# A change to a kernel

A Trainium2 kernel in raw Bass. Each change is traced through the code before it is run; then its result is given, and at the end why.

## The inputs

From the reference program:

~~~python
kernel_name = 'mk_xattn_ffn_d4_seqx_r4_9c0a28'
~~~

The reference program's inputs, by name, type and shape:

~~~text
x: float32 [2, 1024, 256]
ctx_512: float32 [2, 77, 128]
L0_xattn_Wq: float32 [256, 256]
L0_xattn_bq: float32 [256]
L0_xattn_Wk: float32 [128, 256]
L0_xattn_bk: float32 [256]
L0_xattn_Wv: float32 [128, 256]
L0_xattn_bv: float32 [256]
L0_xattn_Wo: float32 [256, 256]
L0_xattn_bo: float32 [256]
L0_ffn_router_indices: int32 [512, 2]
L0_ffn_routing_weights: float32 [512, 8]
L0_ffn_gate_up_proj: float32 [8, 256, 512]
L0_ffn_gate_up_proj_bias: float32 [8, 512]
L0_ffn_down_proj: float32 [8, 256, 256]
L0_ffn_down_proj_bias: float32 [8, 256]
L1_xattn_ln1_g: float32 [256]
L1_xattn_ln1_b: float32 [256]
L1_xattn_ln2_g: float32 [256]
L1_xattn_ln2_b: float32 [256]
L1_xattn_a1_wq: float32 [16, 256, 32]
L1_xattn_a1_wk: float32 [16, 256, 32]
L1_xattn_a1_wv: float32 [16, 256, 32]
L1_xattn_a1_li1_w: float32 [512, 256]
L1_xattn_a1_li1_b: float32 [256]
L1_xattn_a1_lnx_g: float32 [256]
L1_xattn_a1_lnx_b: float32 [256]
L1_xattn_a1_lny_g: float32 [256]
L1_xattn_a1_lny_b: float32 [256]
L1_xattn_a1_ln3_g: float32 [256]
L1_xattn_a1_ln3_b: float32 [256]
L1_xattn_a1_li2_w: float32 [256, 1024]
L1_xattn_a1_li2_b: float32 [1024]
L1_xattn_a1_li3_w: float32 [1024, 256]
L1_xattn_a1_li3_b: float32 [256]
L1_xattn_a2_wq: float32 [16, 256, 32]
L1_xattn_a2_wk: float32 [16, 128, 32]
L1_xattn_a2_wv: float32 [16, 128, 32]
L1_xattn_a2_li1_w: float32 [512, 256]
L1_xattn_a2_li1_b: float32 [256]
L1_xattn_a2_lnx_g: float32 [256]
L1_xattn_a2_lnx_b: float32 [256]
L1_xattn_a2_lny_g: float32 [128]
L1_xattn_a2_lny_b: float32 [128]
L1_xattn_a2_ln3_g: float32 [256]
L1_xattn_a2_ln3_b: float32 [256]
L1_xattn_a2_li2_w: float32 [256, 1024]
L1_xattn_a2_li2_b: float32 [1024]
L1_xattn_a2_li3_w: float32 [1024, 256]
L1_xattn_a2_li3_b: float32 [256]
L1_ffn_w_g: float32 [256, 8]
L1_ffn_c_fc: float32 [8, 256, 1024]
L1_ffn_c_proj: float32 [8, 1024, 256]
L2_xattn_Wq: float32 [256, 256]
L2_xattn_Wkv: float32 [512, 128]
L2_xattn_Wo: float32 [256, 256]
L2_ffn_wqkv: float32 [2, 256, 1536]
L2_ffn_q_scale: float32 [2, 64]
L2_ffn_k_scale: float32 [2, 64]
L2_ffn_wo: float32 [2, 512, 256]
L2_ffn_ln_g: float32 [2, 256]
L2_ffn_ln_b: float32 [2, 256]
L2_ffn_w1: float32 [2, 256, 1364]
L2_ffn_b1: float32 [2, 1364]
L2_ffn_w2: float32 [2, 682, 256]
L2_ffn_b2: float32 [2, 256]
L3_xattn_Wq: float32 [256, 256]
L3_xattn_bq: float32 [256]
L3_xattn_Wk: float32 [128, 256]
L3_xattn_bk: float32 [256]
L3_xattn_Wv: float32 [128, 256]
L3_xattn_bv: float32 [256]
L3_ffn_wg: float32 [256, 8]
L3_ffn_w1: float32 [8, 256, 1024]
L3_ffn_b1: float32 [8, 1024]
L3_ffn_w2: float32 [8, 1024, 256]
L3_ffn_b2: float32 [8, 256]
~~~

## The kernel

This version passes the check below. Parts that the changes do not touch are left out, as marked.

~~~python
from contextlib import ExitStack, contextmanager
import numpy as np
import concourse.bass as bass
from concourse import mybir
F32 = mybir.dt.float32
F32R = mybir.dt.float32r
BF16 = mybir.dt.bfloat16
I32 = mybir.dt.int32
U32 = mybir.dt.uint32
ALU = mybir.AluOpType
ACT = mybir.ActivationFunctionType
AX = mybir.AxisListType
P = 128
# ... lines 14 to 18 left out
D = 256
KD = D // P
# ... lines 21 to 30 left out
def after(n):
    return n + START
# ... lines 33 to 35 left out
def stage(nc, *names):
    with ExitStack() as held:
        sems = [held.enter_context(nc.semaphore(n)) for n in names]
        if sems:
            with nc.Block() as opening:
                @opening.sync
                def _(sp):
                    for s in sems:
                        sp.sem_clear(s)
                        sp.sem_inc(s, START)
        with nc.Block() as block:
            yield (block, *sems)
# ... lines 48 to 58 left out
def build_constants(nc, k, cols_dram, ctx_dram, x_dram):
    with stage(nc, "x_loaded", "vectors_loaded", "ctx_loaded", "pool_step", "ctx_turned", "ctx_copied", "ones_set") as (
# ... lines 61 to 113 left out
def row_norms(dve, step, src, norm, first, n):
# ... lines 115 to 117 left out
    before = step.n
    for u in range(n):
        ins = dve.bn_stats(stats[:, :, u], src[:, first + u, :])
# ... lines 121 to 126 left out
    step(dve.tensor_scalar(var, var, 1.0 / src.shape[2], EPS, ALU.mult, ALU.add))
# ... lines 128 to 135 left out
def normalise_group(dve, g, xn, src, norm, turned, normed):
    for u in range(GT):
# ... lines 138 to 140 left out
        if norm is None:
            dve.tensor_copy(xn[:, u, :], src[:, t, :]).then_inc(normed, 1)
        else:
            dve.tensor_scalar(xn[:, u, :], src[:, t, :], mean_of(norm, t), rstd_of(norm, t),
                              ALU.subtract, ALU.mult).then_inc(normed, 1)
def first_group(dve, norm_step, xn, src, norm, turned, normed, meanwhile=None):
    step = Chain(dve, norm_step)
    row_norms(dve, step, src, norm, 0, GT)
    normalise_group(dve, 0, xn, src, norm, turned, normed)
    if meanwhile is not None:
        meanwhile()
    row_norms(dve, step, src, norm, GT, T - GT)
# ... lines 153 to 165 left out
def copy_group(act, g, xT, psT, gains, turned, copied, xT_read, reads):
    for q in range(2):
# ... lines 168 to 171 left out
        for dst, gain in zip(xT, gains):
            out = dst[:, :, q * 2 * P:(q + 1) * 2 * P].rearrange("p c (u n) -> p c u n", n=P)
            if gain is None:
                act.activation(out, turned_pair, ACT.Copy).then_inc(copied, 1)
# ... lines 176 to 180 left out
def low_part(eng, low, whole, high):
    return eng.tensor_tensor(low, whole, high.bitcast(F32), ALU.subtract)
# ... lines 183 to 187 left out
def ffn(nc, k, src, acc, w1, w2, gain, b1, b2row, glu=False):
    F = w2.shape[0]
    blocks = [(f, min(P, F - f)) for f in range(0, F, P)]
    NB = len(blocks)
# ... lines 192 to 194 left out
    with ExitStack() as held:
        sb = tiles(nc, held)
        w1s, w1h, w1l = (sb(n, [P, KD, w1.shape[1]], t) for n, t in (("w1s", F32), ("w1h", F32R), ("w1l", F32R)))
        w2s, w2h, w2l = (sb(n, [P, NB, D], t) for n, t in (("w2s", F32), ("w2h", F32R), ("w2l", F32R)))
# ... lines 199 to 212 left out
        with stage(nc, "w1_loaded", "w2_loaded", "w_high", "w1_split", "w2_split", "normed", "turned", "copied", "x_high", "x_split",
                   "h_ready", "h_done", "h_high", "h_split", "gate_done", "y_ready", "y_added", "norm_step",
                   "bias_added") as (
                block, w1_loaded, w2_loaded, w_high, w1_split, w2_split, normed, turned, copied, x_high, x_split,
                h_ready, h_done, h_high, h_split, gate_done, y_ready, y_added, norm_step, bias_added):
            @block.sync
            def _(sp):
                sp.dma_start(w1s[:, :, :], w1.rearrange("(c p) f -> p c f", p=P)).then_inc(w1_loaded, 16)
                sp.dma_start(w2s[:, 0:full, :],
                             w2[0:full * P, :].rearrange("(c p) f -> p c f", p=P)).then_inc(w2_loaded, 16)
                if rest:
                    sp.dma_start(w2s[0:rest, full, :], w2[full * P:F, :]).then_inc(w2_loaded, 16)
# ... lines 225 to 227 left out
            def _(pe):
                def first_layer(out, j, f, m, at):
# ... lines 230 to 232 left out
                    mm.then_inc(h_ready, 1)
# ... lines 234 to 243 left out
                def output(g):
                    pe.wait_ge(w2_split, after(NW - 1))
                    pe.wait_ge(h_split, after((g + 1) * NB))
                    for u in range(GT):
# ... lines 248 to 252 left out
                        mm.then_inc(y_ready, 1)
# ... lines 254 to 262 left out
            def _(act):
                hidden = 2 * NB if glu else NB
                def body(g, last):
                    for j, (f, m) in enumerate(blocks):
                        if not glu:
                            act.wait_ge(h_ready, after(g * NB + (j + 1)))
# ... lines 269 to 271 left out
                        else:
                            act.wait_ge(h_ready, after(g * 2 * NB + (2 * j + 1)))
# ... lines 274 to 276 left out
                    if not last:
                        copy_group(act, g + 1, [xT], psT, [gain], turned, copied, h_ready, hidden)
                act.wait_ge(w1_loaded, after(16))
                act.activation(w1h[:, :, :], w1s[:, :, :], ACT.Copy).then_inc(w_high, 1)
                copy_group(act, 0, [xT], psT, [gain], turned, copied, h_ready, hidden)
                act.wait_ge(w2_loaded, after(w2_all))
                for p, c in w2_places:
                    act.activation(w2h[p, c, :], w2s[p, c, :], ACT.Copy).then_inc(w_high, 1)
                each_group(act, body)
            @block.vector
            def _(dve):
                def split_x(g):
# ... lines 289 to 291 left out
                    low_part(dve, xl[:, :, :], xT[:, :, :], xh[:, :, :]).then_inc(x_split, 1)
                def split_h(g, j, m):
# ... lines 294 to 296 left out
                    low_part(dve, hl[0:m, j, :], hw[0:m, j % RING, :], hh[0:m, j, :]).then_inc(h_split, 1)
                def body(g, last):
                    if not last:
                        normalise_group(dve, g + 1, xn, src, norm, turned, normed)
                    dve.wait_ge(y_ready, after(g * GT))
                    for j, (f, m) in enumerate(blocks):
                        if glu:
                            dve.wait_ge(h_ready, after(g * 2 * NB + (2 * j + 2)))
# ... lines 305 to 312 left out
                    for u in range(GT):
                        t = g * GT + u
                        dve.wait_ge(bias_added, after(T))
                        dve.wait_ge(y_ready, after(g * GT + (u + 1)))
                        dve.tensor_tensor(acc[:, t, :], psY[u % 2], acc[:, t, :], ALU.add).then_inc(y_added, 1)
                def split_w1():
                    dve.wait_ge(w_high, after(1))
                    low_part(dve, w1l[:, :, :], w1s[:, :, :], w1h[:, :, :]).then_inc(w1_split, 1)
                    split_x(0)
                first_group(dve, norm_step, xn, src, norm, turned, normed, split_w1)
                each_group(dve, body)
            @block.gpsimd
            def _(pool):
                for n, (p, c) in enumerate(w2_places):
                    pool.wait_ge(w_high, after(n + 2))
                    low_part(pool, w2l[p, c, :], w2s[p, c, :], w2h[p, c, :]).then_inc(w2_split, 1)
                with pool.Fori(0, T) as t:
                    if acc is src:
                        pool.wait_ge(normed, after(t + 1))
                    pool.tensor_tensor(acc[:, t, :], acc[:, t, :], b2s[:, :], ALU.add).then_inc(bias_added, 1)
def project(nc, k, src, gains, turned_jobs, row_jobs, loads):
    with ExitStack() as held:
        sb = tiles(nc, held)
# ... lines 336 to 345 left out
        with stage(nc, "w_loaded", "normed", "turned", "copied", "feat_ready", "feat_out", "row_ready", "row_out",
                   "norm_step") as (
                block, w_loaded, normed, turned, copied, feat_ready, feat_out, row_ready, row_out, norm_step):
            @block.sync
            def _(sp):
                for dst, weights in loads:
                    sp.dma_start(dst, weights).then_inc(w_loaded, 16)
            @block.tensor
            def _(pe):
# ... lines 355 to 371 left out
                pe.wait_ge(w_loaded, after(16 * len(loads)))
                each_group(pe, body)
            @block.scalar
            def _(act):
                last_read, n = (row_ready, NR) if NR else (feat_ready, NF)
                def body(g, last):
                    for j, (w, a, dst, u, f) in enumerate(rows):
                        act.wait_ge(row_ready, after(g * NR + (j + 1)))
                        act.activation(dst[:, 4 * f:4 * f + 4, bass.ds(g * GT + u, 1), :].rearrange("p a t n -> p (a t) n"),
                                       k.ps[:, 5 + j % RING, :].rearrange("p (a n) -> p a n", a=4),
                                       ACT.Copy).then_inc(row_out, 1)
# ... lines 383 to 387 left out
            def _(dve):
                def body(g, last):
                    if not last:
                        normalise_group(dve, g + 1, xn, src, norm, turned, normed)
# ... lines 392 to 396 left out
                first_group(dve, norm_step, xn, src, norm, turned, normed)
# ... lines 398 to 408 left out
def cross_attention(nc, k, d, srcT, QT, O, wk, wv, bk, bvrow, scale):
# ... lines 410 to 413 left out
    with ExitStack() as held:
        sb = tiles(nc, held)
# ... lines 416 to 418 left out
        with ExitStack() as prep:
# ... lines 420 to 424 left out
            with stage(nc, "wk_loaded", "wv_loaded", "zeroed", "rep_made", "k_ready", "k_out", "v_ready", "v_out") as (
# ... lines 426 to 504 left out
        with stage(nc, "pads_zeroed", "q_staged", "s_ready", "shifted", "exp_done", "pt_ready", "pt_copied",
# ... lines 506 to 561 left out
            def _(act):
# ... lines 563 to 567 left out
                def copy_pt(it, c):
                    act.wait_ge(pt_ready, after(it * IT + (c + 1)))
                    act.wait_ge(o_ready, after(it * IT + (c - 1)))
                    act.activation(pT[:, c % 2, :, :].rearrange("p a n -> p (a n)"),
                                   psPT.rearrange("p a n -> p (a n)")[:, 0:5 * P], ACT.Copy).then_inc(pt_copied, 1)
# ... lines 573 to 612 left out
def out_project(nc, k, O, w, brow, add_to, also=None):
    NB = w.shape[0] // P
    with ExitStack() as held:
        sb = tiles(nc, held)
# ... lines 617 to 620 left out
        with stage(nc, "w_loaded", "o_staged", "turned", "copied", "y_ready", "y_added", "summed") as (
                block, w_loaded, o_staged, turned, copied, y_ready, y_added, summed):
            @block.sync
            def _(sp):
                sp.dma_start(ws[:, :, :], w.rearrange("(c p) f -> p c f", p=P)).then_inc(w_loaded, 16)
                if brow is not None:
                    sp.dma_start(bs[:, :], brow).then_inc(w_loaded, 16)
# ... lines 628 to 636 left out
            def _(pe):
                pe.wait_ge(w_loaded, after(32 if brow is not None else 16))
                with pe.Fori(0, T // 2) as i:
# ... lines 640 to 645 left out
                    for u in range(2):
# ... lines 647 to 653 left out
                        mm.then_inc(y_ready, 1)
            @block.scalar
            def _(act):
                with act.Fori(0, T // 2) as i:
                    act.wait_ge(y_ready, after(2 * i))
                    for u in range(2):
                        act.wait_ge(turned, after(2 * i + (u + 1)))
                        act.activation(OT[:, u, :], k.ps[:, u, 0:NB * P], ACT.Copy).then_inc(copied, 1)
            @block.vector
            def _(dve):
                with dve.Fori(0, T // 2) as i:
                    for u in range(2):
                        t = 2 * i + u
                        dve.wait_ge(y_ready, after(2 * i + (u + 1)))
# ... lines 668 to 676 left out
def normalise_context(nc, k, gain, yT):
    with ExitStack() as held:
        sb = tiles(nc, held)
        norm = sb("norm", [P, 11, BATCH])
        cn = sb("cn", [P, BATCH, IMG])
        with stage(nc, "norm_step", "normed", "turned") as (block, norm_step, normed, turned):
# ... lines 683 to 702 left out
def cross_layer(nc, k, d, src, add_to, also, wq, bq, wk, bk, wv, bvrow, wo, borow, gain, ctxT):
    W = 16 * d
    with ExitStack() as outer:
        O = tiles(nc, outer)("O", [P, W // P, T, P])
        with ExitStack() as held:
            sb = tiles(nc, held)
            QT = sb("QT", [P, W // P, TOK])
            with ExitStack() as front:
                wqs = tiles(nc, front)("wqs", [P, KD, W])
                project(nc, k, src, [gain], [(wqs, 0, QT, bq, 1.0)], [],
# ... lines 713 to 724 left out
def self_attention(nc, k, QT, KT, V):
    QB = TB
    NB = BATCH * (16 // HG)
# ... lines 728 to 730 left out
    UNITS = [(h, q) for h in range(HG) for q in range(QB)]
    NU = len(UNITS)
# ... lines 733 to 736 left out
    with ExitStack() as held:
        sb = tiles(nc, held)
# ... lines 739 to 745 left out
        with stage(nc, "split_done", "even_stacked", "odd_stacked", "s_ready", "max_done", "exp_done", "masked",
# ... lines 747 to 751 left out
            def _(sp):
# ... lines 753 to 761 left out
                with sp.Fori(0, NB - 1) as it:
                    for h in range(2, HG + 2):
                        sp.wait_ge(max_done, after(it * NU + QB * (h - 1)))
                        stack(it, h)
                for h in range(2, HG):
                    sp.wait_ge(s_ready, after((NB - 1) * NU + QB * (h - 1)))
                    stack(NB - 1, h)
            @block.gpsimd
            def _(pool):
                with pool.Fori(0, NB) as it:
                    for n, (h, q) in enumerate(UNITS):
                        pool.wait_ge(exp_done, after(it * NU + (n + 1)))
# ... lines 774 to 776 left out
            def _(pe):
                def scores(it, n):
                    h, q = UNITS[n % NU]
                    if q == 0:
                        pe.wait_ge(stacked[h % 2], after(LOAD * 2 * it + LOAD * (n // QB // 2 + 1)))
                    pe.wait_ge(exp_done, after(it * NU + (n - 1)))
# ... lines 783 to 786 left out
                def turn(it, n):
                    q = UNITS[n][1]
                    pe.wait_ge(masked, after(it * NU + (n + 1)))
                    pe.wait_ge(near_copied, after(it * NU + n))
# ... lines 791 to 800 left out
                def values(it, n):
                    h, q = UNITS[n]
                    pe.wait_ge(near_copied, after(it * NU + (n + 1)))
                    if q < HALF:
                        pe.wait_ge(far_copied, after(it * NW + wide_before(n + 1)))
                    pe.wait_ge(o_done, after(it * NU + (n - 1)))
# ... lines 807 to 810 left out
                def units(it, last):
                    for n in range(NU):
                        if n + 2 < NU or not last:
# ... lines 814 to 817 left out
                    values(it, NU - 1)
# ... lines 819 to 824 left out
            def _(act):
                def exps(it, n):
                    act.wait_ge(max_done, after(it * NU + (n + 1)))
                    act.wait_ge(o_done, after(it * NU + (n - 3)))
# ... lines 829 to 831 left out
                def copy_near(it, n):
                    near = min(HALF, QB - UNITS[n][1]) * P
                    act.wait_ge(o_ready, after(it * NU + (n - 1)))
                    act.wait_ge(near_turned, after(it * NU + (n + 1)))
                    act.activation(pT[:, n % 2, 0:near], k.ps[:, 4, 0:near], ACT.Copy).then_inc(near_copied, 1)
                def units(it, last):
                    for n in range(NU):
                        if n + 1 < NU or not last:
# ... lines 840 to 846 left out
            def _(dve):
                def split(it):
                    for j, src in ((0, QT), (2, KT)):
                        dve.tensor_scalar(parts[:, j, :].bitcast(I32), src[:, bass.ds(it * SEQ, SEQ)].bitcast(I32),
                                          HIGH_PART, None, ALU.bitwise_and).then_inc(split_done, 1)
                    dve.wait_ge(split_done, after(4 * it + 2))
                    for j, src in ((1, QT), (3, KT)):
                        dve.tensor_tensor(parts[:, j, :], src[:, bass.ds(it * SEQ, SEQ)], parts[:, j - 1, :],
                                          ALU.subtract).then_inc(split_done, 1)
                def maxima(it, n):
                    dve.wait_ge(s_ready, after(it * NU + (n + 1)))
                    dve.tensor_reduce(neg[:, n % 2:n % 2 + 1], k.ps[:, 2 * (n % 2):2 * (n % 2) + 2, :], AX.XY,
                                      ALU.max, negate=True).then_inc(max_done, 1)
                def copy_far(it, n):
                    near, far = HALF * P, (HALF - UNITS[n][1]) * P
                    dve.wait_ge(o_ready, after(it * NU + (n - 1)))
                    dve.wait_ge(far_turned, after(it * NW + wide_before(n + 1)))
                    dve.tensor_copy(pT[:, n % 2, near:near + far], k.ps[:, 5, 0:far]).then_inc(far_copied, 1)
                def normal(it, n):
                    h, q = UNITS[n]
                    dve.wait_ge(o_ready, after(it * NU + (n + 1)))
                    dve.reciprocal(inv[:, n % 2:n % 2 + 1], rs[:, n % 4:n % 4 + 1]).then_inc(inverse_done, 1)
                    dve.wait_ge(inverse_done, after(it * NU + (n + 1)))
                    dve.tensor_scalar(QT[:, bass.ds((it * QB + q) * P + h * SH, SH)], k.ps[:, 6 + n % 2, 0:SH],
                                      inv[:, n % 2:n % 2 + 1], None, ALU.mult).then_inc(o_done, 1)
                def units(it, last):
                    for n in range(NU):
                        if n == NU - QB - HALF and not last:
# ... lines 875 to 877 left out
                        if n + 2 < NU or not last:
# ... lines 879 to 883 left out
                    normal(it, NU - 1)
# ... lines 885 to 890 left out
def layer1_attention(nc, k, a):
    with ExitStack() as held:
        sb = tiles(nc, held)
# ... lines 894 to 898 left out
        with ExitStack() as outer:
            QT = tiles(nc, outer)("QT", [P, 4, TOK])
            with ExitStack() as inner:
                sb2 = tiles(nc, inner)
                KT, V = sb2("KT", [P, 4, TOK]), sb2("V", [P, 4, T, P])
                with ExitStack() as front:
                    sb3 = tiles(nc, front)
                    ws = [sb3(f"w{n}", [P, KD, 512]) for n in "qkv"]
                    project(nc, k, y,
                            [(k.col(A + "lnx_g"), k.col(A + "lnx_b")), (k.col(A + "lny_g"), k.col(A + "lny_b"))],
                            [(ws[0], 0, QT, None, float(SH) ** -0.5), (ws[1], 1, KT, None, 1.0)], [(ws[2], 1, V)],
                            [(w[:, :, :], turned_weights(a[A + n])) for w, n in zip(ws, ("wq", "wk", "wv"))])
# ... lines 911 to 924 left out
def add_rows(nc, k, rows):
    with stage(nc) as (block,):
# ... lines 927 to 929 left out
def layer_norm_rows(nc, k, src, dst, gain, a=None, keep=None):
    with ExitStack() as held:
        sb = tiles(nc, held)
# ... lines 933 to 935 left out
        with stage(nc, "gain_loaded", "norm_step", "scaled", "src_kept") as (
                block, gain_loaded, norm_step, scaled, src_kept):
            @block.sync
            def _(sp):
                if keep is not None:
                    sp.dma_start(keep, src[:, :, :].rearrange("p t d -> p (t d)")).then_inc(src_kept, 16)
# ... lines 942 to 947 left out
            def _(dve):
                step = Chain(dve, norm_step)
                row_norms(dve, step, src, norm, 0, T)
                if gain is not None:
                    dve.wait_ge(gain_loaded, after(32))
                for g in range(G):
                    for u in range(GT):
                        t = g * GT + u
                        if gain is None:
                            dve.tensor_scalar(dst[:, t, :], src[:, t, :], mean_of(norm, t), rstd_of(norm, t),
                                              ALU.subtract, ALU.mult)
                        else:
                            ins = dve.scalar_tensor_tensor(out=part[:, u, :], in0=src[:, t, :], scalar=mean_of(norm, t),
# ... lines 961 to 969 left out
def layer3_attention(nc, k, a):
    with ExitStack() as held:
        sb = tiles(nc, held)
# ... lines 973 to 975 left out
        with ExitStack() as front:
# ... lines 977 to 980 left out
            with stage(nc, "wk_loaded", "wv_loaded", "k_ready", "v_ready") as (
# ... lines 982 to 1013 left out
        with stage(nc, "q_staged", "s_ready", "max_done", "exp_done", "pt_ready", "pt_copied", "o_ready",
# ... lines 1015 to 1044 left out
            def _(act):
                with act.Fori(0, T // 2) as i:
# ... lines 1047 to 1051 left out
                    for u in range(2):
                        act.wait_ge(pt_ready, after(2 * i + (u + 1)))
                        act.activation(pT[0:CTX, u, :], k.ps[0:CTX, 2 + u, 0:P], ACT.Copy).then_inc(pt_copied, 1)
# ... lines 1055 to 1071 left out
def shift_rows(nc, k, x, h):
    H = D // 2
    with stage(nc, "zeroed", "moved", "copied") as (block, zeroed, moved, copied):
# ... lines 1075 to 1086 left out
def local_qkv(nc, k, a, layer, h, ws, bb, ab, QT, KT, V):
    with ExitStack() as held:
        sb = tiles(nc, held)
# ... lines 1090 to 1093 left out
        with stage(nc, "tables_loaded", "scaled") as (block, tables_loaded, scaled):
# ... lines 1095 to 1122 left out
        with stage(nc, "w_loaded", "normed", "turned", "copied", "qk_ready", "qk_out", "v_ready", "v_out", "squared",
                   "products", "summed", "ss_ready", "root_ready", "chain", "rotated", "qkt_ready", "qkt_out") as (
                block, w_loaded, normed, turned, copied, qk_ready, qk_out, v_ready, v_out, squared,
                products, summed, ss_ready, root_ready, chain, rotated, qkt_ready, qkt_out):
            @block.sync
            def _(sp):
                sp.dma_start(ws[:, :, :], turned_weights(a["L2_ffn_wqkv"][layer])).then_inc(w_loaded, 16)
# ... lines 1130 to 1142 left out
            def _(pe):
                def group(g):
                    turn_group(pe, g, k, xn, psT, normed, turned, copied, 1)
                    pe.wait_ge(w_loaded, after(16))
# ... lines 1147 to 1169 left out
            def _(act):
# ... lines 1171 to 1175 left out
                def tile(g, u):
                    act.wait_ge(qk_ready, after(g * GT + (u + 1)))
                    act.wait_ge(products, after(g * GT + (u - 1)))
                    act.activation(qk[:, u % 2, :, :], k.ps[:, 2 + 2 * (u % 2):4 + 2 * (u % 2), :],
                                   ACT.Copy).then_inc(qk_out, 1)
# ... lines 1181 to 1187 left out
                    act.activation(V[:, :, bass.ds(g * GT + u + 1, 1), :].rearrange("p a t n -> p (a t) n"),
                                   k.ps[:, 6, :].rearrange("p (a n) -> p a n", a=4), ACT.Copy).then_inc(v_out, 1)
                def copy_qk(g, u):
                    if isinstance(g, int) and (g, u) == (G - 1, GT - 2):
                        roots(G - 1, GT - 1)
                    for j, dst in enumerate((QT, KT)):
                        act.wait_ge(qkt_ready, after(g * 2 * GT + (2 * u + j + 1)))
                        at = (g * GT + u + 1) * P
                        act.activation(dst[:, :, bass.ds(at, P)], k.ps[:, 7, :].rearrange("p (c n) -> p c n", c=4),
                                       ACT.Copy).then_inc(qkt_out, 1)
# ... lines 1198 to 1246 left out
def local_attention(nc, k, QT, KT, V, O):
    HB = P // LD
    with ExitStack() as held:
        sb = tiles(nc, held)
# ... lines 1251 to 1256 left out
        with stage(nc, "pool_step") as (block, pool_step):
# ... lines 1258 to 1272 left out
        with stage(nc, "q_staged", "s_ready", "max_done", "exp_done", "near_turned", "near_copied", "far_turned",
# ... lines 1274 to 1335 left out
            def _(act):
# ... lines 1337 to 1345 left out
                def copy_near(i, c):
                    act.wait_ge(near_turned, after(i * N4 + (c + 1)))
                    act.wait_ge(o_ready, after(i * N4 + (c - 1)))
                    act.activation(pT[:, c % 2, 0:4, :].rearrange("p a n -> p (a n)"), k.ps[:, 4, :],
                                   ACT.Copy).then_inc(near_copied, 1)
# ... lines 1351 to 1390 left out
def layer2_ffn(nc, k, a):
    with ExitStack() as held:
# ... lines 1393 to 1395 left out
        for layer in range(2):
            with ExitStack() as outer:
                O = tiles(nc, outer)("O", [P, 4, T, P])
                with ExitStack() as inner:
# ... lines 1400 to 1408 left out
                    with stage(nc, "zeroed") as (block, zeroed):
# ... lines 1410 to 1422 left out
        with stage(nc, "x_back") as (block, x_back):
# ... lines 1424 to 1429 left out
def layer0_ffn(nc, k, a):
    NT = 4
    NF = 2
    with ExitStack() as held:
        sb = tiles(nc, held)
# ... lines 1435 to 1449 left out
        with stage(nc, "loaded", "normed", "turned", "copied", "h_ready", "picked", "weights_turned",
                   "weights_copied", "y_ready", "norm_step") as (
                block, loaded, normed, turned, copied, h_ready, picked, weights_turned, weights_copied, y_ready,
# ... lines 1453 to 1462 left out
            def _(dve):
# ... lines 1464 to 1476 left out
                for t in range(NT):
                    dve.wait_ge(y_ready, after(t + 1))
                    dve.tensor_tensor(k.x[:, t, :], k.x[:, t, :], k.ps[:, 3 + t, 0:D], ALU.add)
            @block.tensor
            def _(pe):
# ... lines 1482 to 1488 left out
                for t in range(NT):
                    pe.matmul(k.ps[:, 3 + t, 0:D], weightT[:, t, :], bd[:, :], start=True, stop=True).then_inc(y_ready, 1)
            @block.scalar
            def _(act):
                copy_group(act, 0, [xT], psT, [None], turned, copied, h_ready, 1)
        with stage(nc, "first_loaded", "second_loaded", "h_ready", "h_read", "gate_ready", "up_ready", "sig_ready",
                   "prod_ready", "inter_done", "y_ready", "y_added") as (
                block, first_loaded, second_loaded, h_ready, h_read, gate_ready, up_ready, sig_ready,
                prod_ready, inter_done, y_ready, y_added):
            w_loaded = (first_loaded, second_loaded)
            @block.sync
            def _(sp):
                with sp.Fori(0, E // 2) as i:
                    for e in range(2):
                        sp.wait_ge(y_ready, after(2 * NT * i))
                        sp.dma_start(gu[e][:, :, :], a["L0_ffn_gate_up_proj"][bass.ds(2 * i + e, 1)].rearrange(
                            "e (c p) f -> p (e c) f", p=P)).then_inc(w_loaded[e], 16)
                        sp.dma_start(dn[e][:, :, :], a["L0_ffn_down_proj"][bass.ds(2 * i + e, 1)].rearrange(
                            "e (c p) f -> p (e c) f", p=P)).then_inc(w_loaded[e], 16)
            @block.tensor
            def _(pe):
                def hidden(i, e):
                    pe.wait_ge(w_loaded[e], after(32 * (i + 1)))
                    for f in range(NF):
# ... lines 1513 to 1518 left out
                        mm.then_inc(h_ready, 1)
                def down(i, e):
                    pe.wait_ge(inter_done, after(2 * NF * i + NF * (e + 1)))
                    for t in range(NT):
# ... lines 1523 to 1526 left out
                        mm.then_inc(y_ready, 1)
# ... lines 1528 to 1533 left out
            def _(dve):
                def gates(i, e):
                    dve.wait_ge(inter_done, after(2 * NF * i + NF * e))
                    for f in range(NF):
                        n = 2 * NF * i + NF * e + f
                        col = lambda half: bias_cols[:, bass.ds((2 * i + e) * 4 + NF * half + f, 1)]
                        dve.wait_ge(h_ready, after(n + 1))
# ... lines 1541 to 1551 left out
                with dve.Fori(0, E // 2) as i:
                    gates(i, 0)
                    gates(i, 1)
                    for e in range(2):
                        for t in range(NT):
                            dve.wait_ge(y_ready, after(2 * NT * i + (NT * e + t + 1)))
# ... lines 1558 to 1576 left out
def route(nc, k, rows, wg, cap, top, slots, gather_at, scatter_at, weights):
    with ExitStack() as held:
        sb = tiles(nc, held)
# ... lines 1580 to 1583 left out
        with stage(nc, "w_loaded", "normed", "turned", "copied", "logits_ready") as (
                block, w_loaded, normed, turned, copied, logits_ready):
            @block.sync
            def _(sp):
                sp.dma_start(wgs[:, :, :], turned_weights(wg)).then_inc(w_loaded, 16)
# ... lines 1589 to 1597 left out
            def _(pe):
                pe.wait_ge(w_loaded, after(16))
# ... lines 1600 to 1622 left out
        with stage(nc, "dve_step", "exp_asked", "exp_done", "chosen", "ranked", "spare_made") as (
# ... lines 1624 to 1629 left out
            def _(dve):
                step = Chain(dve, dve_step)
                def first_best(values, j):
                    step(dve.tensor_reduce(best[:, j, :], values, AX.X, ALU.max))
                    step(dve.tensor_tensor(cand[:, :, :], values, wide(best[:, j, :]), ALU.is_equal))
                    step(dve.tensor_tensor(cand[:, :, :], cand[:, :, :], experts(e8[:, :]), ALU.mult))
                    step(dve.tensor_reduce(first[:, j, :], cand[:, :, :], AX.X, ALU.min))
                    step(dve.tensor_tensor(oh[:, j], experts(e8[:, :]), wide(first[:, j, :]), ALU.is_equal))
                step(dve.tensor_scalar(e8[:, :], k.eidx[:, :], -8.0, None, ALU.add))
                step(dve.tensor_copy(flat(lg[:, :, :]), k.ps[:, 2, 0:T * E]))
                if top == 2:
                    first_best(lg[:, :, :], 0)
                    step(dve.scalar_tensor_tensor(out=less[:, :, :], in0=oh[:, 0], scalar=NEG, in1=lg[:, :, :],
                                                  op0=ALU.mult, op1=ALU.add))
                    first_best(less[:, :, :], 1)
                    dve.tensor_tensor(dif[:, :], best[:, 1, :], best[:, 0, :], ALU.subtract).then_inc(exp_asked, 1)
                    step(dve.tensor_reduce(total[:, :], oh[:, 0].rearrange("p t e -> p e t"), AX.X, ALU.add))
                    dve.tensor_copy(all_total[:, :, :], experts(total[:, :])).then_inc(chosen, 1)
                    dve.wait_ge(exp_done, after(1))
                    step(dve.tensor_scalar(den[:, :], gate[:, 1, :], 1.0, None, ALU.add))
                    step(dve.reciprocal(gate[:, 0, :], den[:, :]))
                    step(dve.tensor_tensor(gate[:, 1, :], gate[:, 1, :], gate[:, 0, :], ALU.mult))
                else:
                    step(dve.tensor_reduce(best[:, 0, :], lg[:, :, :], AX.X, ALU.max))
                    dve.tensor_tensor(lg[:, :, :], lg[:, :, :], wide(best[:, 0, :]), ALU.subtract).then_inc(exp_asked, 1)
                    dve.wait_ge(exp_done, after(1))
                    step(dve.tensor_reduce(den[:, :], less[:, :, :], AX.X, ALU.add))
                    step(dve.reciprocal(dif[:, :], den[:, :]))
                    step(dve.tensor_tensor(less[:, :, :], less[:, :, :], wide(dif[:, :]), ALU.mult))
                    first_best(less[:, :, :], 0)
                    step(dve.tensor_copy(gate[:, 0, :], best[:, 0, :]))
                    dve.tensor_copy(den[:, :], best[:, 0, :]).then_inc(chosen, 1)
                dve.wait_ge(spare_made, after(1))
                for j in range(top):
                    dve.wait_ge(ranked, after(j + 1))
                    step(dve.tensor_tensor(flat(cand[:, :, :]), k.ps[:, 3 + j, 0:T * E], flat(oh[:, j]), ALU.mult))
                    step(dve.tensor_reduce(rank[:, :], cand[:, :, :], AX.X, ALU.add))
                    step(dve.tensor_scalar(keep[:, :], rank[:, :], float(cap), None, ALU.is_lt))
                    step(dve.tensor_tensor(weights[:, j, :], gate[:, j, :], keep[:, :], ALU.mult))
                    step(dve.tensor_scalar(slot[:, :], first[:, j, :], 8.0, float(cap), ALU.add, ALU.mult))
                    step(dve.tensor_tensor(slot[:, :], slot[:, :], rank[:, :], ALU.add))
                    step(dve.tensor_tensor(slot[:, :], slot[:, :], keep[:, :], ALU.mult))
                    step(dve.tensor_copy(gather_at[:, j, :], slot[:, :]))
                    step(dve.tensor_scalar(keep[:, :], keep[:, :], -1.0, 1.0, ALU.mult, ALU.add))
                    step(dve.tensor_tensor(keep[:, :], keep[:, :], spare[:, j, :], ALU.mult))
                    step(dve.tensor_tensor(slot[:, :], slot[:, :], keep[:, :], ALU.add))
                    step(dve.tensor_copy(scatter_at[:, j, :], slot[:, :]))
            @block.scalar
            def _(act):
                act.wait_ge(exp_asked, after(1))
                if top == 2:
                    act.activation(gate[:, 1, :], dif[:, :], ACT.Exp).then_inc(exp_done, 1)
                else:
                    act.activation(less[:, :, :], lg[:, :, :], ACT.Exp).then_inc(exp_done, 1)
            @block.tensor
            def _(pe):
                pe.wait_ge(chosen, after(1))
                for j in range(top):
                    mine = flat(oh[:, j])
                    out = k.ps[:, 3 + j, :]
                    pe.matmul(out[:, 0:T * E], k.upper[:, :], mine, start=True, stop=False)
                    if j:
                        pe.matmul(out[:, 0:T * E], k.ones[:, :], flat(all_total[:, :, :]), start=False, stop=False)
                    for s in range(1, T):
                        mm = pe.matmul(out[:, s * E:T * E], k.ones[:, :], mine[:, 0:(T - s) * E], start=False,
                                       stop=(s == T - 1))
                    mm.then_inc(ranked, 1)
def run_experts(nc, k, sent, made, w1, w2, cap, b1, b2):
    NU = cap // P
    parts = 1 if cap <= 512 else 2
    CN = cap // parts
    NB = w2.shape[1] // P
    HN = parts * NB
    BANKS, RING = 3, 4
    pairs = [(u, min(2, NU - u)) for u in range(0, NU, 2)]
    NPR = len(pairs)
    W = NB * P // 2
    pieces = [(0, c, slice(m * W, (m + 1) * W)) for c in range(KD) for m in range(2)]
    W1P = len(pieces)
    pieces += [(1, slice(j, j + 2), slice(0, D)) for j in range(0, NB, 2)]
# ... lines 1710 to 1716 stand in the diff
        b2s = [sb(f"b2s{e}", [P, D]) for e in range(2)] if b2 is not None else None
        xT, xh, xl = (sb(n, [P, KD, cap], t) for n, t in (("xT", F32), ("xh", F32R), ("xl", F32R)))
# ... lines 1719 to 1729 stand in the diff
                    for e in range(2):
                        body(i, e, 2 * i + e, False)
                for e in range(2):
                    body(E // 2 - 1, e, E - 2 + e, e == 1)
            @block.sync
            def _(sp):
# ... lines 1736 to 1744 stand in the diff
                def store(n, e):
                    sp.wait_ge(y_copied, after(NU * (n + 1)))
                    sp.dma_start(made[bass.ds(n * cap, cap), :].rearrange("(p u) d -> p u d", u=NU),
                                 ys[e][:, :, :]).then_inc(stored, 16)
# ... lines 1749 to 1760 stand in the diff
                for e in range(2):
                    store(E - 2 + e, e)
                sp.wait_ge(stored, after(16 * E))
            @block.tensor
            def _(pe):
                def turn(n, e):
                    for j, (u, m) in enumerate(pairs):
                        pe.wait_ge(copied, after(NPR * n + slot_free(j, NPR, 2)))
                        for v in range(m):
                            for c in range(KD):
                                mm = pe.transpose(k.ps[:, j % 2, (c * m + v) * P:(c * m + v + 1) * P],
                                                  xs[e][:, u + v, c * P:(c + 1) * P], k.ident[:, :])
                        mm.then_inc(turned, 1)
                def body(i, e, n, last):
                    pe.wait_ge(w_low, after(NP * n + W1P))
                    pe.wait_ge(x_split, after(n + 1))
                    for m in range(HN):
                        at, j = m // NB * CN, m % NB
                        pe.wait_ge(h_done, after(HN * n + slot_free(m, HN, BANKS)))
                        for c in range(KD):
                            b = slice(j * P, (j + 1) * P)
                            mm = product(pe, k.ps[:, 2 + m % BANKS, 0:CN], (high[e][0][:, c, b], low[e][0][:, c, b]),
                                         (xh[:, c, at:at + CN], xl[:, c, at:at + CN]),
                                         start=(c == 0), stop=(c == KD - 1))
                        mm.then_inc(h_ready, 1)
                    if not last:
                        pe.wait_ge(x_loaded[1 - e], after(16 * (i + 1 + e)))
                        turn(n + 1, 1 - e)
                    pe.wait_ge(w_low, after(NP * (n + 1)))
                    pe.wait_ge(h_split, after(HN * (n + 1)))
                    for u in range(NU):
                        pe.wait_ge(y_copied, after(NU * n + slot_free(u, NU, 3)))
                        for j in range(NB):
                            b = slice(u * P, (u + 1) * P)
                            mm = product(pe, k.ps[:, 5 + u % 3, 0:D], (hh[:, j, b], hl[:, j, b]),
                                         (high[e][1][:, j, :], low[e][1][:, j, :]), start=(j == 0), stop=(j == NB - 1))
                        mm.then_inc(y_ready, 1)
                pe.wait_ge(x_loaded[0], after(16))
                turn(0, 0)
                each_expert(pe, body)
            @block.scalar
# ... lines 1802 to 1808 stand in the diff
                        act.wait_ge(h_ready, after(HN * n + (m + 1)))
                        act.wait_ge(h_split, after(HN * n + (m - RING + 1)))
                        bias = 0.0 if b1 is None else b1[:, bass.ds(n * NB + j, 1)]
                        act.activation(hw[:, m % RING, :], k.ps[:, 2 + m % BANKS, 0:CN],
# ... lines 1813 to 1822 stand in the diff
            @block.gpsimd
            def _(pool):
# ... lines 1825 to 1831 stand in the diff
            def _(dve):
                def split_x(n):
                    for j, (u, m) in enumerate(pairs):
                        dve.wait_ge(turned, after(NPR * n + (j + 1)))
                        if j == 0:
                            dve.wait_ge(h_ready, after(HN * n))
                        dve.tensor_copy(xT[:, :, u * P:(u + m) * P], k.ps[:, j % 2, 0:KD * m * P].rearrange(
                            "p (c n) -> p c n", c=KD)).then_inc(copied, 1)
                    dve.wait_ge(copied, after(NPR * (n + 1)))
                    dve.tensor_copy(xh[:, :, :], xT[:, :, :]).then_inc(x_high, 1)
                    dve.wait_ge(x_high, after(n + 1))
                    low_part(dve, xl[:, :, :], xT[:, :, :], xh[:, :, :]).then_inc(x_split, 1)
                def body(i, e, n, last):
                    dve.wait_ge(y_ready, after(NU * n))
                    for m in range(HN):
                        at, j = m // NB * CN, m % NB
                        h, whole = hh[:, j, at:at + CN], hw[:, m % RING, :]
                        dve.wait_ge(h_done, after(HN * n + (m + 1)))
                        dve.tensor_copy(h, whole).then_inc(h_high, 1)
                        dve.wait_ge(h_high, after(HN * n + (m + 1)))
                        low_part(dve, hl[:, j, at:at + CN], whole, h).then_inc(h_split, 1)
                    if not last:
                        split_x(n + 1)
                    dve.wait_ge(stored, after(16 * 2 * i))
                    if b2 is not None:
                        dve.wait_ge(b_loaded[e], after(16 * (i + 1)))
                    for u in range(NU):
                        dve.wait_ge(y_ready, after(NU * n + (u + 1)))
                        psY = k.ps[:, 5 + u % 3, 0:D]
                        if b2 is None:
                            dve.tensor_copy(ys[e][:, u, :], psY).then_inc(y_copied, 1)
                        else:
                            dve.tensor_tensor(ys[e][:, u, :], psY, b2s[e][:, :], ALU.add).then_inc(y_copied, 1)
                split_x(0)
                each_expert(dve, body)
def mixture(nc, k, wg, w1, w2, cap, top, b1=None, b2=None):
    slots = E * cap
    ID = nc.next_id()
    sent = nc.dram_tensor(f"sent_{ID}", (slots + top * TOK, D), F32).ap()
    made = nc.dram_tensor(f"made_{ID}", (slots, D), F32).ap()
    rows_sent, *rows_fetched = k.mixture_sems[top]
    with ExitStack() as held:
        sb = tiles(nc, held)
        gather_at, scatter_at = (sb(n, [P, top, T], U32) for n in ("gather_at", "scatter_at"))
        weights = sb("weights", [P, top, T])
        with ExitStack() as inner:
            sb2 = tiles(nc, inner)
            rows = sb2("rows", [P, T, D])
            zeros = sb2("zeros", [P, 2048])
            layer_norm_rows(nc, k, k.x, rows, None)
            with stage(nc, "zeroed", "filled") as (block, zeroed, filled):
                @block.vector
                def _(dve):
                    dve.memset(zeros[:, :], 0.0).then_inc(zeroed, 1)
                @block.sync
                def _(sp):
                    n = slots * D // P // 2048
                    sp.wait_ge(zeroed, after(1))
                    for j in range(n):
                        sp.dma_start(sent[0:slots, :].rearrange("(p r) d -> p (r d)", p=P)[:, j * 2048:(j + 1) * 2048],
                                     zeros[:, :]).then_inc(filled, 16)
                    sp.wait_ge(filled, after(16 * n))
            route(nc, k, rows, wg, cap, top, slots, gather_at, scatter_at, weights)
            with stage(nc) as (block,):
                @block.gpsimd
                def _(pool):
                    for j in range(top):
                        for t in range(T):
                            pool.indirect_dma_start(
                                sent, bass.IndirectOffsetOnAxis(ap=scatter_at[:, j, t:t + 1], axis=0),
                                rows[:, t, :], None).then_inc(rows_sent, 16)
                    pool.wait_ge(rows_sent, 16 * top * T)
        run_experts(nc, k, sent, made, w1, w2, cap, b1, b2)
        back = sb("back", [P, top, T, D])
        with stage(nc, "added") as (block, added):
            @block.gpsimd
            def _(pool):
                for t in range(T):
                    for j in range(top):
                        pool.indirect_dma_start(
# ... lines 1912 to 1927 left out
def layer1_ffn(nc, k, a):
    w1, w2 = a["L1_ffn_c_fc"], a["L1_ffn_c_proj"]
    cap = 2 * TOK * 5 // 4 // E
    cap += cap % 2
    mixture(nc, k, a["L1_ffn_w_g"], w1, w2, cap, 2)
# ... lines 1933 to 1943 left out
def build(nc, a, out, layers=range(8)):
    ncols = sum(n for _, n in COLUMNS)
    with ExitStack() as held:
        sb = tiles(nc, held)
# ... lines 1948 to 1974 left out
        with stage(nc, "stored") as (block, stored):
# ... lines 1976 to 2005 left out
    of = dict(a)
# ... lines 2007 to 2029 left out
~~~

## The check

Each version is built for the chip and then run in the instruction-level simulator with its race detector on. The run must end, and the outputs must be finite and agree with the reference within bounds. A version can fail by a data race, a semaphore race, a deadlock, NaN or inf, wrong values, a read of memory that it has not written, or a refusal by the build. The simulator fills memory that was never written with NaN and refuses most reads of bytes that still belong to an earlier tile. The race detector takes semaphore waits and drains, with what follows from them, as order. Queue order serves between TensorE's matmuls and transposes, except in the row-tile case below; on another engine it does not order a compute instruction's write after an earlier compute instruction's read, whatever the distance. It also counts as data races, when nothing orders them, two engines on one PSUM bank and 32-partition quadrant, reads included; two matmuls from different row tiles of one tiling mode into one bank and quadrant; and two Pool instructions in which different Q7 cores both read or both write the same 16 partitions, the cores being counted from each operand's start partition. A wait on an engine's compute instruction covers its earlier compute instructions. Most reads of SBUF or PSUM bytes last written under another tensor's name are refused, padding included.

## Change 1, to the kernel above

~~~diff
--- before.py
+++ after.py
@@ -1710,7 +1710,7 @@
     NP = len(pieces)
     with ExitStack() as held:
         sb = tiles(nc, held)
-        raw = (sb("w1s", [P, KD, NB * P]), sb("w2s", [P, NB, D]))
+        raw = [(sb(f"w1s{e}", [P, KD, NB * P]), sb(f"w2s{e}", [P, NB, D])) for e in range(2)]
         high = [(sb(f"w1h{e}", [P, KD, NB * P], F32R), sb(f"w2h{e}", [P, NB, D], F32R)) for e in range(2)]
         low = [(sb(f"w1l{e}", [P, KD, NB * P], F32R), sb(f"w2l{e}", [P, NB, D], F32R)) for e in range(2)]
         xs = [sb(f"xs{e}", [P, NU, D]) for e in range(2)]
@@ -1719,11 +1719,12 @@
         hw = sb("hw", [P, RING, CN])
         hh, hl = sb("hh", [P, NB, cap], F32R), sb("hl", [P, NB, cap], F32R)
         ys = [sb(f"ys{e}", [P, NU, D]) for e in range(2)]
-        with stage(nc, "w_loaded", "even_x_loaded", "odd_x_loaded", "even_b_loaded", "odd_b_loaded", "w_high", "w_low",
+        with stage(nc, "even_w_loaded", "odd_w_loaded", "even_x_loaded", "odd_x_loaded", "even_b_loaded", "odd_b_loaded", "w_high", "w_low",
                    "turned", "copied", "x_high", "x_split", "h_ready", "h_done", "h_high", "h_split", "y_ready",
                    "y_copied", "stored") as (
-                block, w_loaded, even_x_loaded, odd_x_loaded, even_b_loaded, odd_b_loaded, w_high, w_low,
+                block, even_w_loaded, odd_w_loaded, even_x_loaded, odd_x_loaded, even_b_loaded, odd_b_loaded, w_high, w_low,
                 turned, copied, x_high, x_split, h_ready, h_done, h_high, h_split, y_ready, y_copied, stored):
+            w_loaded = (even_w_loaded, odd_w_loaded)
             x_loaded, b_loaded = (even_x_loaded, odd_x_loaded), (even_b_loaded, odd_b_loaded)
             def each_expert(eng, body):
                 with eng.Fori(0, E // 2 - 1) as i:
@@ -1736,9 +1737,9 @@
                 def load(n, e):
                     sp.dma_start(xs[e][:, :, :], sent[bass.ds(n * cap, cap), :].rearrange(
                         "(p u) d -> p u d", u=NU)).then_inc(x_loaded[e], 16)
-                    for w, src in zip(raw, (w1, w2)):
+                    for w, src in zip(raw[e], (w1, w2)):
                         sp.dma_start(w[:, :, :], src[bass.ds(n, 1)].rearrange("e (c p) f -> p (e c) f", p=P)
-                                     ).then_inc(w_loaded, 16)
+                                     ).then_inc(w_loaded[e], 16)
                 def load_bias(n, e):
                     if b2 is not None:
                         sp.dma_start(b2s[e][:, :], b2[bass.ds(n, 1), :].to_broadcast([P, D])).then_inc(b_loaded[e], 16)
@@ -1749,12 +1750,11 @@
                 load(0, 0)
                 load_bias(0, 0)
                 load_bias(1, 1)
-                sp.wait_ge(w_low, after(NP))
                 load(1, 1)
                 with sp.Fori(0, E // 2 - 1) as i:
                     for e in range(2):
                         n = 2 * i + e
-                        sp.wait_ge(w_low, after(NP * (n + 2)))
+                        sp.wait_ge(y_ready, after(NU * n + 1))
                         load(n + 2, e)
                         store(n, e)
                         load_bias(n + 2, e)
@@ -1802,7 +1802,7 @@
             def _(act):
                 def high_piece(q, e):
                     w, a, b = pieces[q]
-                    act.activation(high[e][w][:, a, b], raw[w][:, a, b], ACT.Copy).then_inc(w_high, 1)
+                    act.activation(high[e][w][:, a, b], raw[e][w][:, a, b], ACT.Copy).then_inc(w_high, 1)
                 def body(i, e, n, last):
                     for m in range(HN):
                         j = m % NB
@@ -1813,10 +1813,10 @@
                                        ACT.Gelu if b1 is None else ACT.Relu, bias=bias).then_inc(h_done, 1)
                         if m < NP and not last:
                             if m == 0:
-                                act.wait_ge(w_loaded, after(32 * (n + 2)))
+                                act.wait_ge(w_loaded[1 - e], after(32 * (i + 1 + e)))
                                 act.wait_ge(y_ready, after(NU * n))
                             high_piece(m, 1 - e)
-                act.wait_ge(w_loaded, after(32))
+                act.wait_ge(w_loaded[0], after(32))
                 for q in range(NP):
                     high_piece(q, 0)
                 each_expert(act, body)
@@ -1825,7 +1825,7 @@
                 def low_pieces(n, e):
                     for q, (w, a, b) in enumerate(pieces):
                         pool.wait_ge(w_high, after(NP * n + (q + 1)))
-                        low_part(pool, low[e][w][:, a, b], raw[w][:, a, b], high[e][w][:, a, b]).then_inc(w_low, 1)
+                        low_part(pool, low[e][w][:, a, b], raw[e][w][:, a, b], high[e][w][:, a, b]).then_inc(w_low, 1)
                 low_pieces(0, 0)
                 each_expert(pool, lambda i, e, n, last: None if last else low_pieces(n + 1, 1 - e))
             @block.vector
~~~

### Trace

1. Inventory, in diff order.
   - `raw` changes from one pair (`w1s`, `w2s`) to two pairs indexed by `e`.
   - The stage has `even_w_loaded` and `odd_w_loaded` in place of `w_loaded`, bound as a pair.
   - `load(n, e)` writes `raw[e]` and increments `w_loaded[e]`.
   - SP loses `wait_ge(w_low, after(NP))` before `load(1, 1)`. In the loop, `w_low >= NP*(n+2)` becomes `y_ready >= NU*n+1`.
   - ACT's `high_piece` reads `raw[e]`. Its waits become `w_loaded[1 - e] >= 32*(i+1+e)` and `w_loaded[0] >= 32`.
   - Pool's `low_part` reads `raw[e]`.

2. Who writes the new tiles before the first read? `load(0, 0)` writes both tiles of `raw[0]`. Its two DMAs each add 16 to `w_loaded[0]`, so ACT's `wait_ge(w_loaded[0], after(32))` needs both in full. The Trainium skill's DMA page says only the full count means that all data has landed. `load(1, 1)` fills `raw[1]` with a separate semaphore. Pool reads `raw[e]` after `w_high`, which ACT raises only after its load wait. Closed.

3. ACT's counts. In body n it prepares expert n+1 in set 1-e.
   - i=0, e=0, n=0: expert 1 is the first odd load, and the wait is 32*(0+1+0)=32. Correct.
   - i=0, e=1, n=1: expert 2 is the second even load, and the wait is 32*(0+1+1)=64. Correct.
   - A middle trip, i=1, e=0, n=2: expert 3, second odd load, wait 64. Then e=1: expert 4, third even load, wait 96.
   - The last preparing body is i=E/2-1, e=0. Expert E-1 is odd load number E/2, and the wait is 32*E/2. SP issued it as `load(n+2, 1)` at i=E/2-2. The value is reached. At e=1 `last` is True, so there is no wait.
   
   The counts hold.

4. Is `load(1, 1)` safe without its old wait? That wait protected the single raw pair from being overwritten while expert 0's pieces were read. Now the load writes `raw[1]` and `xs[1]`, which nothing in this stage has used. No other DMA in flight increments `w_loaded[1]` or `x_loaded[1]`. Closed by `zip(raw[e], (w1, w2))`.

5. Does `y_ready >= NU*n+1` cover all readers of `raw[e]` for expert n before `load(n+2, e)`? The first increment in body n is preceded on PE by `pe.wait_ge(w_low, after(NP * (n + 1)))`. At n=0 that is NP, all of Pool's pieces for expert 0. At n=1 it is 2*NP. Each Pool piece has waited for its `w_high`, so all ACT reads of `raw[e]` for n are finished too. PE's increment sits on the product after that wait. The chain ACT, Pool, PE, SP is made of waits throughout. Piece count: pieces 0..NP-1 each increment both semaphores once, so NP*(n+1) is exact. Closed for weights.

6. Does it cover `xs[e]`? `turn(n, e)` ran on PE in body n-1, or before the loop for n=0. The output product of body n is later on PE, and the skill says matmuls complete in program order. The detector also takes a wait on a compute instruction to cover that engine's earlier compute instructions. `turn(n+1, 1-e)` reads the other xs tile, which `load(n+2, e)` does not touch. Closed.

7. Could an increment of `load(n+2, e)` satisfy a wait meant for expert n? ACT's wait for expert n on `w_loaded[e]` precedes its high pieces, hence `w_low`, hence `y_ready`. PE's `x_loaded[e]` wait for expert n precedes `turn(n, e)`, also before the `y_ready`. Both waits have passed before SP issues the new loads. Even and odd loads now overlap, but on different semaphores. With one shared count, loads of experts 0 and 1 would have mixed, and the pair prevents this.

8. Can SP's new wait deadlock? At n=0 it needs one output of expert 0. PE body 0 needs `x_split` for 0, `w_low` up to NP, `h_split`, and `x_loaded[1] >= 16` for `turn(1, 1)`. That load is issued before the loop, so `y_ready` arrives. At n=1, body 1 needs expert 2 in xs[0], from `load(2, 0)` issued at n=0. SP gets from there to n=1 through `store(0, 0)`, which needs `y_copied` of NU. DVE's part of that: `split_x(1)` needs turned data of expert 1, and then `stored >= 0`, and `b_loaded[0] >= 16`, satisfied by the opening `load_bias`. For general n, body n needs load n+1, issued after `y_ready` of n-1 and after store n-2, both earlier than body n's outputs. No cycle. ACT in body n waits for load n+1 as well, with the same dependencies. In the last SP trip, n=E-3, `load(E-1, 1)` waits for output of expert E-3, which exists.

9. Did the removed waits also protect other buffers?
   - `store` still waits for `y_copied >= NU*(n+1)`, so `ys[e]` is complete.
   - `load_bias(n+2, e)` follows that same wait, so all DVE reads of `b2s[e]` are done.
   - DVE rewriting `ys[e]` waits for `stored >= 32*i`. For e=0 this gates expert 2i's copies, so store 2i cannot be issued before stores 0..2i-1 finish. For e=1 store 2i may be in flight, but DVE passed the same threshold at e=0 already.
   
   None of these depended on `w_low` at SP.

10. High and low sets. ACT writes `high[1-e]` for n+1 after `y_ready >= NU*n`, meaning every output of n-1, the last reader of that set on PE. Pool's reads of that set for n-1 are covered through `w_low`. Pool writes `low[1-e]` after `w_high`, behind the same wait. The piece order is untouched: `w_loaded` and `y_ready` are awaited at m==0 only, and later pieces follow.

11. Legality. DMA writes F32 SBUF from DRAM; ACT copies SBUF to SBUF; Pool takes SBUF operands of equal shapes at partition 0. The two new tiles have distinct names. One semaphore more gives 19 in this stage, while `ffn` opens 20.

12. Space. Growth is one pair: KD*NB*P*4 + NB*D*4 bytes, or 2048*NB per partition. If NB were 8, that is 16 KiB. T, E and the resident constants stand in left-out lines, so the total cannot be formed. With an assumed cap of 640 and NB of 8, the stage's tiles were about 16+64+10+2+15+5+40+10 = 162 KiB and become 178 KiB. An assumed T of 16 adds 16 KiB for `k.x`, giving 194 KiB plus constants against about 208 KiB. This is an unproved risk, not a finding.

13. Weighing. No race, count error or cycle was found. The riskiest new access is the DMA of expert n+2 into `raw[e]` after only the first output of expert n. It is closed by `pe.wait_ge(w_low, after(NP * (n + 1)))`, which stands before that output. The remaining doubt is SBUF room. The forecast is a pass.

Verdict before the run: it passes the check (chance of passing: 83 in 100).

### Result

The version passed the check.

## Why change 1 passed

A near version failed with a data race:

~~~text
RaceCondition: Single-core race (core 0)
WRITE(w2s0_10978) without proper synchronization with prior op READ(w2s0_10978) which is Pool instruction #465, but this WRITE is only synchronized with Pool instructions through #464. The current op is SDMA packets on HWDGE queue of SP (qSPDynamicHW) engines 0,1,2,3,4,5,6,7,8,9,10,11,12,13,14,15 (#318 on engine 0).
Prior Instruction I-12677 :  PL TensorTensor wait:S[w_high]>=13 out=[dt.float32r@w2l0_10986_set:[[2048, 128], [1, 512]]] in=[dt.float32@w2s0_10978_set:[[2048, 128], [1, 512]], dt.float32@w2h0_10982_set:[[2048, 128], [1, 512]]] op=AluOpType.subtract  update:S[w_low]++1
[cut]
~~~

From that version to this one:

~~~diff
--- before.py
+++ after.py
@@ -1755,5 +1755,5 @@
                     for e in range(2):
                         n = 2 * i + e
-                        sp.wait_ge(h_ready, after(HN * n + 1))
+                        sp.wait_ge(y_ready, after(NU * n + 1))
                         load(n + 2, e)
                         store(n, e)
~~~

The risky access is the DMA of expert n+2 into `raw[e]` while Pool may still be reading expert n's weights there. SP's `wait_ge(y_ready, after(NU * n + 1))` needs one output of body n. PE reaches its output products only after `pe.wait_ge(w_low, after(NP * (n + 1)))`, which means that all NP pieces of expert n have been read by Pool. Each Pool piece waited on `w_high`, so ACT's reads are finished too.

The near version waited for `h_ready` at `HN * n + 1`. The first hidden product needs only `w_low` at `NP * n + W1P`, the four w1 pieces. The w2 pieces were uncovered. The message names this pair: the DMA's write of `w2s0_10978` is ordered with Pool through #464, and #465 is a `subtract` that reads that tensor, two rows of 256 (`[1, 512]`). That #465 is expert 0's first w2 piece is likely, since START is not printed.

The deciding rule is the checker's, shown in the message: with no drain between them, a DMA's write needs a wait that covers a compute engine's earlier read. The count that each wait reaches comes from the code.

On a chip. No chip run of this version is shown, and a pass in the simulator leaves that open.

The trace in hindsight. The forecast was right. Step 5 decided it, by following the first `y_ready` back to `w_low` at `NP * (n + 1)`. The near version's race is the hazard that this step closed.

Step 11 is false in "`ffn` opens 20": its list holds 19 names, as many as this stage now has.

Step 12 rested on assumed NB, cap and T and on left-out tiles. Its terms do sum to 162 KiB, and the row stride of 2048 in the message gives NB = 8, so the growth is 16 KiB. The pass settles that the space suffices.

To carry over. When a reload's wait moves from the readers' own semaphore to a later engine's, find what that engine had waited for before that increment, and check that it counts every piece read from the buffer, not just the first weight's.
